# Routed-output scatter-add: completion waits of the two accumulating row DMAs of each expert tile

A Trainium2 kernel in raw Bass, reviewed for correctness before it was run.

## The reference

~~~python
import numpy as np
import jax
import jax.numpy as jnp
def _softmax(x, axis=-1):
    return jax.nn.softmax(x, axis=axis)
def _gelu(x):
    return jax.nn.gelu(x, approximate=True)
def _silu(x):
    return jax.nn.silu(x)
def _sigmoid(x):
    return jax.nn.sigmoid(x)
def _layernorm(x, axis=-1, eps=1e-05):
    m = jnp.mean(x, axis=axis, keepdims=True)
    v = jnp.var(x, axis=axis, keepdims=True)
    return (x - m) / jnp.sqrt(v + eps)
def _scatter_add(tgt, idx, src, axis=0):
    return tgt.at[idx].add(src)
def _segment_sum(src, seg, n):
    return jax.ops.segment_sum(src, seg, n)
kernel_name = 'mk_sandwich_d1_jaxref_r4_043234'
def setup_inputs(seed: int=0):
    np.random.seed(seed)
    _w = jnp.asarray
    def _L0_attn_setup():
        import jax, jax.numpy as jnp
        import numpy as np
        D_MODEL = 256
        N_HEADS = 32
        HEAD_DIM = D_MODEL // N_HEADS
        EPS = 1e-05
        key = jax.random.key(seed)
        ks = jax.random.split(key, 6)
        B, S = (2, 512)
        scale = 1.0 / np.sqrt(D_MODEL)
        return {'x': jax.random.normal(ks[0], (B, S, D_MODEL), dtype=jnp.float32), 'Wqkv_w': jax.random.normal(ks[1], (3 * D_MODEL, D_MODEL), dtype=jnp.float32) * scale, 'Wqkv_b': jax.random.normal(ks[2], (3 * D_MODEL,), dtype=jnp.float32) * 0.01, 'gn_w': jnp.ones((D_MODEL,), dtype=jnp.float32), 'gn_b': jnp.zeros((D_MODEL,), dtype=jnp.float32), 'out_w': jax.random.normal(ks[3], (D_MODEL, D_MODEL), dtype=jnp.float32) * scale, 'out_b': jax.random.normal(ks[4], (D_MODEL,), dtype=jnp.float32) * 0.01}
    _L0_attn_in = _L0_attn_setup()
    def _L0_ffn_setup():
        import jax, jax.numpy as jnp
        import numpy as np
        TOP_K = 2
        def _ffn(x, gw, uw, dw):
            return jax.nn.silu(x @ gw.T) * (x @ uw.T) @ dw.T
        key = jax.random.key(seed)
        ks = jax.random.split(key, 8)
        w = lambda k, shape: jax.random.normal(k, shape, jnp.float32) * 0.02
        return dict(x=jax.random.normal(ks[0], (4, 512, 256), jnp.float32), gate_w=w(ks[1], (8, 256)), expert_gate=w(ks[2], (8, 704, 256)), expert_up=w(ks[3], (8, 704, 256)), expert_down=w(ks[4], (8, 256, 704)), shared_gate=w(ks[5], (704, 256)), shared_up=w(ks[6], (704, 256)), shared_down=w(ks[7], (256, 704)))
    _L0_ffn_in = _L0_ffn_setup()
    _d = {'L0_attn_x': _L0_attn_in['x'], 'L0_attn_Wqkv_w': _L0_attn_in['Wqkv_w'], 'L0_attn_Wqkv_b': _L0_attn_in['Wqkv_b'], 'L0_attn_gn_w': _L0_attn_in['gn_w'], 'L0_attn_gn_b': _L0_attn_in['gn_b'], 'L0_attn_out_w': _L0_attn_in['out_w'], 'L0_attn_out_b': _L0_attn_in['out_b'], 'L0_ffn_gate_w': _L0_ffn_in['gate_w'], 'L0_ffn_expert_gate': _L0_ffn_in['expert_gate'], 'L0_ffn_expert_up': _L0_ffn_in['expert_up'], 'L0_ffn_expert_down': _L0_ffn_in['expert_down'], 'L0_ffn_shared_gate': _L0_ffn_in['shared_gate'], 'L0_ffn_shared_up': _L0_ffn_in['shared_up'], 'L0_ffn_shared_down': _L0_ffn_in['shared_down']}
    _x0 = _d['L0_attn_x']
    _d['L0_attn_x'] = jax.random.normal(jax.random.fold_in(jax.random.key(seed), 1), (8, 512, 256), dtype=_x0.dtype)
    del _x0
    return _d
def reference(L0_attn_x, L0_attn_Wqkv_w, L0_attn_Wqkv_b, L0_attn_gn_w, L0_attn_gn_b, L0_attn_out_w, L0_attn_out_b, L0_ffn_gate_w, L0_ffn_expert_gate, L0_ffn_expert_up, L0_ffn_expert_down, L0_ffn_shared_gate, L0_ffn_shared_up, L0_ffn_shared_down):
    def _L0_attn_ref(x, Wqkv_w, Wqkv_b, gn_w, gn_b, out_w, out_b):
        import jax, jax.numpy as jnp
        import numpy as np
        D_MODEL = 256
        N_HEADS = 32
        HEAD_DIM = D_MODEL // N_HEADS
        EPS = 1e-05
        B, S, Dm = x.shape
        H, Dh = (N_HEADS, HEAD_DIM)
        qkv = x @ Wqkv_w.T + Wqkv_b
        qkv = qkv.reshape(B, S, 3, H, Dh)
        q, k, v = (qkv[:, :, 0], qkv[:, :, 1], qkv[:, :, 2])
        a = jnp.einsum('bthd,bshd->bhts', q, k)
        ctx = jnp.einsum('bhts,bshd->bthd', a, v)
        g = ctx.transpose(0, 2, 3, 1)
        mean = g.mean(axis=(2, 3), keepdims=True)
        var = ((g - mean) ** 2).mean(axis=(2, 3), keepdims=True)
        gh = (g - mean) * jax.lax.rsqrt(var + EPS)
        gh = gh * gn_w.reshape(H, Dh, 1) + gn_b.reshape(H, Dh, 1)
        ctx = gh.transpose(0, 3, 1, 2).reshape(B, S, Dm)
        return ctx @ out_w.T + out_b
    def _L0_ffn_ref(x, gate_w, expert_gate, expert_up, expert_down, shared_gate, shared_up, shared_down):
        import jax, jax.numpy as jnp
        import numpy as np
        TOP_K = 2
        def _ffn(x, gw, uw, dw):
            return jax.nn.silu(x @ gw.T) * (x @ uw.T) @ dw.T
        B, S, H = x.shape
        xf = x.reshape(-1, H)
        T = xf.shape[0]
        E = expert_gate.shape[0]
        shared = _ffn(xf, shared_gate, shared_up, shared_down)
        logits = xf @ gate_w.T
        probs = jax.nn.softmax(logits, axis=-1)
        topw, topi = jax.lax.top_k(probs, TOP_K)
        topw = topw / (topw.sum(-1, keepdims=True) + 1e-20)
        comb = jnp.zeros((T, E), xf.dtype).at[jnp.arange(T)[:, None], topi].add(topw)
        def body(acc, ws):
            gw, uw, dw, wcol = ws
            return (acc + _ffn(xf, gw, uw, dw) * wcol[:, None], None)
        routed, _ = jax.lax.scan(body, jnp.zeros_like(xf), (expert_gate, expert_up, expert_down, comb.T))
        return (shared + routed).reshape(B, S, H)
    x = L0_attn_x
    x = x + _layernorm(_L0_attn_ref(_layernorm(x, axis=-1), L0_attn_Wqkv_w, L0_attn_Wqkv_b, L0_attn_gn_w, L0_attn_gn_b, L0_attn_out_w, L0_attn_out_b), axis=-1)
    x = x + _layernorm(_L0_ffn_ref(_layernorm(x, axis=-1), L0_ffn_gate_w, L0_ffn_expert_gate, L0_ffn_expert_up, L0_ffn_expert_down, L0_ffn_shared_gate, L0_ffn_shared_up, L0_ffn_shared_down), axis=-1)
    return x
_drawn_inputs = setup_inputs
def setup_inputs(seed=0):
    import zlib
    import numpy as np
    out = dict(_drawn_inputs(seed))
    spreads = {'L0_attn_gn_w': (1.0, 0.2), 'L0_attn_gn_b': (0.0, 0.1)}
    factors = {}
    for name, (base, spread) in spreads.items():
        noise = np.random.default_rng([zlib.crc32(name.encode()), seed]).standard_normal(out[name].shape)
        drawn = base * np.exp(spread * noise) if base else spread * noise
        out[name] = jnp.asarray(drawn.astype(out[name].dtype))
    for name, factor in factors.items():
        out[name] = (out[name] * factor).astype(out[name].dtype)
    return out
~~~

## The kernel before

This version passed the check below.

Parts that the change does not touch are left out, as marked.

~~~python
from contextlib import ExitStack
import concourse.bass as bass
from concourse import mybir
F32 = mybir.dt.float32
F16 = mybir.dt.float16
I32 = mybir.dt.int32
ALU = mybir.AluOpType
ACT = mybir.ActivationFunctionType
AX = mybir.AxisListType
P = 128
B, S, D = 8, 512, 256
HD = 8
TOK = B * S
NT = S // P
KD = D // P
E = 8
F = 704
FC = 6
GU = 2 * F
GJ = GU // P
TW = 256
TT = TW // P
NTILE = 2 * TOK // TW + E - 1
NCOL = NTILE * TT
NTB = TOK // P
EPS = 1e-5
X_SCALE = 2.0 ** 11
SLOT_GU = 2 * KD * GU
SLOT_DN = FC * 2 * D
NSLOT = E + 1
ORDER = [("ln1_stats",), ("G", 0), ("H", 0), ("ctx",), ("ctx_out",), ("G", 1), ("channel_stats",), ("H", 1), ("prep_end", 4), ("G", 2),
# ... lines 32 to 38 left out
FIRST_HALF = ("ln1_stats", "ln1_apply", "turn1", "turn1_out", "q", "q_out", "kv", "kv_out", "state", "state_out")
TAIL = [("G", 0), ("route_probs",), ("H", 0), ("G", 1), ("route_top1",), ("H", 1), ("G", 2), ("D", 0), ("H", 2), ("G", 3), ("D", 1), ("route_top2",), ("H", 3),
# ... lines 41 to 45 left out
KV_USES = [10, 11, 12, 13]
USES_FIRST = [TURN1, TURN1 + 1, QU, QU + 1] + KV_USES + [STATE]
USES_SECOND = [CTX, CTX + 1, GMEAN, GVAR, OUT, OUT + 1, TURN2, TURN2 + 1, LOGIT]
# ... lines 49 to 52 left out
def build(nc, x_in, Wqkv, bqkv, gn_w, gn_b, Wout, bout, gate_w, eg, eu, ed, sg, su, sd, out):
    xf = x_in.rearrange("b s d -> (b s) d")
    of = out.rearrange("b s d -> (b s) d")
    with ExitStack() as ctx:
        def sb(name, cols, dt=F32, parts=P):
            return ctx.enter_context(nc.sbuf_tensor(name, [parts, cols], dt))
        def sem(name):
            return ctx.enter_context(nc.semaphore(name))
        xn2_d = nc.dram_tensor("xn2_d", (TOK, D), F32, kind="Internal").ap()
        x2_d = nc.dram_tensor("x2_d", (TOK, D), F32, kind="Internal").ap()
        acc_d = nc.dram_tensor("acc_d", (TOK + P, D), F32, kind="Internal").ap()
# ... lines 64 to 81 left out
        hT = sb("hT", FC * 2 * TW, F16)
        ysb = sb("ysb", TT * D)
        ident = sb("ident", P)
        mask = sb("mask", P)
# ... lines 86 to 120 left out
        OHB = 4
# ... lines 122 to 128 left out
        idx_s = ones[:, 0:NCOL].bitcast(I32)
        xg = attw[:, 0:1024].rearrange("p (r t d) -> p r t d", r=2, t=TT)
        xt16 = att[:, 0:1024].bitcast(F16).rearrange("p (r h k s) -> p r h k s", r=2, h=2, k=KD)
        GB = 4
        NGRP = B // GB
# ... lines 134 to 137 left out
        ps = [ctx.enter_context(nc.psum_tensor(f"ps{i}", [P, 512], F32)) for i in range(8)]
# ... lines 139 to 208 left out
        yw_made = sem("yw_made")
        scattered = sem("scattered")
        y_added = sem("y_added")
        x2_loaded = [sem(f"x2_loaded{r}") for r in range(4)]
# ... lines 213 to 227 left out
        def scale_of(slot, n, lo=0, hi=P):
            return sc[lo:hi, bass.ds(slot * 4 + n, 1)]
        def passed(eng):
            eng.sem_inc(wait_passed, 1)
        READ = {LOGIT: (logits_made, 1, 1), STATE: (state_made, 1, 1), GMEAN: (gmean_made, 1, 1), GVAR: (gvar_made, 1, 1)}
# ... lines 233 to 238 left out
            return att_ps[n % 2]
        def bank_ready(pe, b, n):
            here = [m for m in uses(b) if m < n and m % 2 == n % 2]
            if not here and isinstance(b, int) and b < 0:
                return
            rnd, m = (b, here[-1]) if here else (b - 1, [m for m in uses(b - 1) if m % 2 == n % 2][-1])
            s, per, count = READ[m]
            pe.wait_ge(s, (rnd + 1 if m in USES_FIRST else rnd) * per + count)
        def use_done(eng, b, n):
            before = 0 if isinstance(b, int) and b < 0 else len(USES_FIRST) + b * (len(USES_FIRST) + len(USES_SECOND))
            eng.wait_ge(att_done, before + uses(b).index(n) + 1)
        def steps(b):
            for step in ORDER:
                kind = step[0]
                prepares = kind in ("prep_max", "prep_scale", "prep")
                if isinstance(b, int) and b < 0 and kind not in FIRST_HALF and not prepares:
                    continue
                if isinstance(b, int) and b <= 0 and kind in ("G", "D", "H", "prep_end"):
                    continue
                if isinstance(b, int) and b == B - 1 and (kind in FIRST_HALF or prepares):
                    continue
                yield step
            if isinstance(b, int) and b < 0:
                for n in range(4, 9):
                    yield "prep", n
        def xg_ps(r):
            return ps[6 + r][:, :].rearrange("p (k s) -> p k s", k=KD)
        GROUPS = [("gu", k, j, min(4, GJ - j)) for k in range(KD) for j in (0, 4, 8)] + [("dn", 0, c, 2) for c in (0, 2, 4)]
        NG = len(GROUPS)
        block = ctx.enter_context(nc.Block())
        @block.sync
        def _(sp):
            sp.dma_start(att[:, 0:1536].rearrange("p (j d) -> p j d", j=6), Wqkv.rearrange("(j p) d -> p j d", p=P)).then_inc(wqkv_staged, 16)
            sp.dma_start(att[:, 1536:2048].rearrange("p (j d) -> p j d", j=2), Wout.rearrange("(j p) d -> p j d", p=P)).then_inc(wqkv_staged, 16)
            sp.dma_start(att[0:E, 2048:2304], gate_w).then_inc(wqkv_staged, 16)
            sp.dma_start(att[0:2, 2304:2432], bqkv[0:D].rearrange("(k p) -> k p", p=P)).then_inc(wqkv_staged, 16)
            sp.dma_start(att[0:2, 2432:2560], gn_w.rearrange("(k p) -> k p", p=P)).then_inc(wqkv_staged, 16)
            sp.dma_start(att[0:2, 2560:2688], gn_b.rearrange("(k p) -> k p", p=P)).then_inc(wqkv_staged, 16)
            sp.dma_start(kvb, bqkv[D:3 * D].rearrange("(o n) -> o n", o=1).to_broadcast([P, 2 * D])).then_inc(setup_loaded, 16)
            sp.dma_start(outb, bout.rearrange("(o n) -> o n", o=1).to_broadcast([P, D])).then_inc(setup_loaded, 16)
            def load_stage(g_src, u_src, d_src, gu, dn):
                n5 = 5 * P
                sp.dma_start(gu[:, 0:5, :], g_src[0:n5].rearrange("(j p) d -> p j d", p=P)).then_inc(stage_loaded, 16)
                sp.dma_start(gu[:, 5:10, :], u_src[0:n5].rearrange("(j p) d -> p j d", p=P)).then_inc(stage_loaded, 16)
                sp.dma_start(gu[0:64, 10, :], g_src[n5:F]).then_inc(stage_loaded, 16)
                sp.dma_start(gu[64:P, 10, :], u_src[n5:F]).then_inc(stage_loaded, 16)
                sp.dma_start(dn[:, :, 0:F], d_src.rearrange("(t p) f -> p t f", p=P)).then_inc(stage_loaded, 16)
                sp.dma_start(dn[:, :, F:F + 64], d_src[:, n5:F].rearrange("(t p) f -> p t f", p=P)).then_inc(stage_loaded, 16)
            def load_expert(e, gu, dn):
                load_stage(eg[bass.ds(e, 1)].rearrange("e f d -> (e f) d"), eu[bass.ds(e, 1)].rearrange("e f d -> (e f) d"),
                           ed[bass.ds(e, 1)].rearrange("e d f -> (e d) f"), gu, dn)
            def load_x(b):
                sp.dma_start(xn, xf[bass.ds(b * S, S), :].rearrange("(t p) d -> p t d", p=P)).then_inc(x_loaded, 16)
            def stage_slot(s):
                sp.wait_ge(prep_turned, s * NG)
                load_expert(s - 1, stg_gu, stg_dn)
            def batch(b):
                if not isinstance(b, int) or b > 0:
                    sp.wait_ge(xn2_stored, b * 16)
                    use_done(sp, b - 1, TURN2 + 1)
                sp.dma_start(xres, xf[bass.ds(b * S, S), :].rearrange("(t p) d -> p t d", p=P)).then_inc(xres_loaded, 16)
                if not isinstance(b, int) or 0 < b < B - 1:
                    stage_slot(b + 1)
                sp.wait_ge(x2_made, b + 1)
                sp.dma_start(x2_d[bass.ds(b * S, S), :].rearrange("(t p) d -> p t d", p=P), xres).then_inc(x2_stored, 16)
                if not isinstance(b, int) or b > 0:
                    store_shared(2 * b - 2)
                sp.wait_ge(xn2_made, b + 1)
                sp.dma_start(xn2_d[bass.ds(b * S, S), :].rearrange("(t p) d -> p t d", p=P), xres).then_inc(xn2_stored, 16)
                if not isinstance(b, int) or b < B - 1:
                    if not isinstance(b, int) or b < B - 2:
                        use_done(sp, b, STATE)
                        load_x(b + 2)
                if not isinstance(b, int) or b > 0:
                    store_shared(2 * b - 1)
            def store_shared(t):
                sp.wait_ge(y_made, (t + 3) * TT)
                sp.dma_start(acc_d[bass.ds(t * TW, TW), :].rearrange("(t p) d -> p t d", p=P),
                             ysb[:, :].rearrange("p (t d) -> p t d", t=TT)).then_inc(y_stored, 16)
            sp.dma_start(acc_d[TOK:TOK + P, :], xf[0:P, :]).then_inc(setup_loaded, 16)
            sp.wait_ge(setup_turned, 8)
            load_x(0)
            load_stage(sg, su, sd, stg_gu, stg_dn)
            use_done(sp, -1, STATE)
            load_x(1)
            stage_slot(1)
            batch(0)
            with sp.Fori(1, B - 2) as b:
                batch(b)
            batch(B - 2)
            batch(B - 1)
            sp.wait_ge(x2_stored, B * 16)
            sp.wait_ge(xn2_stored, B * 16)
            sp.wait_ge(xhl_made, B * KD)
            sp.wait_ge(logits_made, B)
            sp.wait_ge(prep_lo, B * NG)
            load_expert(E - 1, last_gu, last_dn)
            for u in range(2):
                store_shared(2 * B - 2 + u)
            def load_rows(arr, src, loaded):
                for n in range(B):
                    if n >= GB:
                        sp.wait_ge(loaded[n - GB], 16)
                    sp.dma_start(arr[:, n], src[n * S:(n + 1) * S, :].rearrange("(t p) d -> p t d", p=P)).then_inc(loaded[n % GB], 16)
            sp.wait_ge(dn_done, FC * (2 * B + NTILE + 1))
            load_rows(x2_rows, x2_d, x2_loaded)
            sp.wait_ge(scattered, 16 * TT * NTILE)
            load_rows(y_rows, acc_d, acc_loaded)
            with sp.Fori(0, B) as n:
                sp.wait_ge(out_made, n + 1)
                sp.dma_start(of[bass.ds(n * S, S), :].rearrange("(t p) d -> p t d", p=P), rows_of(x2_rows, 0, n)).then_inc(out_stored, 16)
            sp.wait_ge(out_stored, 16 * B)
        @block.gpsimd
        def _(pool):
            g = nc.gpsimd
            g.memset(ident[:, :], 0.0).then_inc(link_p, 1)
            g.memset(ones[:, :], 1.0).then_inc(link_p, 1)
            g.memset(upper[:, :], 1.0).then_inc(link_p, 1)
            g.memset(mask[:, :], 1.0).then_inc(link_p, 1)
            g.memset(mhalf[:, :], -0.5).then_inc(link_p, 1)
            g.iota(iota_i, pattern=[[1, P]], base=0, channel_multiplier=0).then_inc(link_p, 1)
            pool.wait_ge(link_p, 6)
            g.affine_select(out=ident[:, :], in_=ident[:, :], compare_op=ALU.not_equal, fill=1.0, base=0,
                            pattern=[[-1, P]], channel_multiplier=1).then_inc(const_made, 1)
            g.affine_select(out=upper[:, :], in_=upper[:, :], compare_op=ALU.is_gt, fill=0.0, base=0,
                            pattern=[[1, P]], channel_multiplier=-1).then_inc(const_made, 1)
            m3 = mask[:, :].rearrange("p (h c) -> p h c", c=HD)
            g.affine_select(out=m3, in_=m3, compare_op=ALU.is_ge, fill=0.0, base=0,
                            pattern=[[-HD, P // HD], [0, HD]], channel_multiplier=1).then_inc(link_p, 1)
            pool.wait_ge(link_p, 7)
            g.affine_select(out=m3, in_=m3, compare_op=ALU.is_ge, fill=0.0, base=HD - 1,
                            pattern=[[HD, P // HD], [0, HD]], channel_multiplier=-1).then_inc(const_made, 1)
            g.tensor_copy(iota[:, :], iota_i).then_inc(const_made, 1)
            g.iota(lohi_i[:, 0:NTB], pattern=[[P, NTB]], base=0, channel_multiplier=1).then_inc(link_p, 1)
            g.iota(posi[:, 0:E], pattern=[[-1, E]], base=E, channel_multiplier=0).then_inc(link_p, 1)
            pool.wait_ge(link_p, 9)
            g.tensor_copy(tokf[:, :], lohi_i[:, 0:NTB]).then_inc(const_made, 1)
            g.tensor_copy(rev[:, :], posi[:, 0:E]).then_inc(const_made, 1)
            def root(n, b, cols):
                pool.wait_ge(ve_made[n], b + 1)
                g.tensor_tensor(rstd[n][:, 0:cols], ve[n][:, 0:cols], mhalf[:, 0:cols], ALU.pow).then_inc(rstd_made[n], 1)
            def prep_scale(s):
                pool.wait_ge(max_made, 4 * s + 4)
                passed(pool)
                g.partition_all_reduce(mxa[:, :], mx[:, :], P, bass.bass_isa.ReduceOp.max).then_inc(maxall_made, 1)
            def batch(b):
                for step in steps(b):
                    if step[0] == "ln1_stats":
                        root(LN1, b + 1, NT)
                    if step[0] == "prep_scale":
                        prep_scale(b + 1)
                    if step[0] == "ctx_norm":
                        root(GN, b, KD)
                    if step[0] == "lno_stats":
                        root(LNO, b, NT)
                    if step[0] == "x2":
                        root(LN2, b, NT)
            batch(-1)
            batch(0)
            with pool.Fori(1, B - 1) as b:
                batch(b)
            batch(B - 1)
            pool.wait_ge(onehot_ready, 1)
            def remainders(j, h, first):
                if not first:
                    pool.wait_ge(onehot_lo_made, j - 1)
                g.tensor_copy(lo_col[:, 2 * h:2 * h + 2], lof.rearrange("p (m j) -> p m j", m=2)[:, :, bass.ds(j, 1)]).then_inc(lo_col_made, 1)
                pool.wait_ge(lo_col_made, j + 1)
                if not first:
                    pool.wait_ge(onehot_used, j - 1)
                passed(pool)
                for m in range(2):
                    ins = g.tensor_scalar(oh_lo[:, 2 * h + m, :], iota[:, :], lo_col[:, 2 * h + m:2 * h + m + 1], None, ALU.is_equal)
                ins.then_inc(onehot_lo_made, 1)
            remainders(0, 0, True)
            remainders(1, 1, True)
            with pool.Fori(1, NTB // 2) as jj:
                remainders(2 * jj, 0, False)
                remainders(2 * jj + 1, 1, False)
            prep_scale(B)
            pool.wait_ge(idx_made, 2)
            pool.wait_ge(xn2_stored, B * 16)
            def gather_x(i, r, first):
                if not first:
                    pool.wait_ge(xg_turned, i - 1)
                    pool.wait_ge(xg_loaded[r], 16 * (i - r))
                g.tensor_copy(idxc[:, 2 * r:2 * r + 2], idx[:, bass.ds(i * TT, TT)]).then_inc(idxc_made, 1)
                pool.wait_ge(idxc_made, i + 1)
                passed(pool)
                for t in range(TT):
                    g.indirect_dma_start(xg[:, r, t, :], None, xn2_d,
                                         bass.IndirectOffsetOnAxis(ap=idxc[:, 2 * r + t:2 * r + t + 1], axis=0)).then_inc(xg_loaded[r], 16)
            def scatter(i, after=True):
                pool.wait_ge(y_made, (2 * B + i + 3) * TT)
                g.tensor_copy(idxc[:, 4:6], idx_s[:, bass.ds(i * TT, TT)]).then_inc(idxs_made, 1)
                pool.wait_ge(idxs_made, i + 1)
                passed(pool)
                for t in range(TT):
                    g.indirect_dma_start(acc_d, bass.IndirectOffsetOnAxis(ap=idxc[:, 4 + t:5 + t], axis=0), ysb[:, t * D:(t + 1) * D], None,
                                         compute_op=ALU.add).then_inc(scattered, 16)
                    pool.wait_ge(scattered, 16 * (TT * i + t + 1))
                    passed(pool)
                pool.sem_inc(y_added, 1)
            gather_x(0, 0, True)
            gather_x(1, 1, True)
            pool.wait_ge(y_stored, 16 * (2 * B + 1))
            pool.wait_ge(setup_loaded, 48)
            gather_x(2, 0, False)
            scatter(0)
            with pool.Fori(3, NTILE - 1, 2) as i:
                gather_x(i, 1, False)
                scatter(i - 2)
                gather_x(i + 1, 0, False)
                scatter(i - 1)
            scatter(NTILE - 2)
            scatter(NTILE - 1)
        @block.scalar
        def _(act):
            a = nc.scalar
            act.sem_inc(y_made, 2 * TT)
            act.sem_inc(y_stored, 16)
            act.sem_inc(y_added, 1)
            for n in range(8):
                act.wait_ge(setup_turned, n + 1)
                src = att_bank(n)
                if n < 6:
                    k, j = n // 3, 2 * (n % 3)
                    a.copy(wqkvT[:, k, j * P:(j + 2) * P], src[:, 0:256]).then_inc(setup_copied, 1)
                elif n == 6:
                    a.copy(attw[:, 1536:2048], src[:, :]).then_inc(setup_copied, 1)
                else:
                    a.copy(gateT[:, :], src[:, 0:16]).then_inc(link_v, 1)
                    a.copy(colv[:, 0:6], src[:, 16:22]).then_inc(setup_copied, 1)
            def gate_up(t, c, slot):
                q = t * FC + c
                act.wait_ge(gu_done, q + 1)
                passed(act)
                if c < FC - 1:
                    a.activation(silu[:, c % 2 * TW:(c % 2 + 1) * TW], gu_ps[c % 2][:, 0:TW], ACT.Silu,
                                 scale=scale_of(slot, 0)).then_inc(silu_made, 1)
                else:
                    a.activation(silu[64:P, TW:2 * TW], gu_ps[1][0:64, 0:TW], ACT.Silu,
                                 scale=scale_of(slot, 0, 0, 64)).then_inc(silu_made, 1)
            def hidden_hi(t, c):
                q = t * FC + c
                act.wait_ge(h_made, q + 3)
                act.wait_ge(dn_done, q + 1)
                h = hf[:, c % 2 * TW:(c % 2 + 1) * TW]
                o = hT[:, c * 2 * TW:c * 2 * TW + TW]
                if c < FC - 1:
                    a.copy(o, h).then_inc(hi_made, 1)
                else:
                    a.copy(o[0:64], h[64:P])
                    a.copy(o[64:P], h[64:P]).then_inc(hi_made, 1)
            def y_out(t, u, slot, routed=None):
                act.wait_ge(dn_done, FC + (t + 1) * FC)
                if routed is None:
                    act.wait_ge(y_stored, 16 * (t + 1))
                else:
                    act.wait_ge(y_added, routed + 1)
                    act.wait_ge(yw_made, routed + 1)
                passed(act)
                for tt in range(TT):
                    by = scale_of(slot, 2) if routed is None else yw[:, tt:tt + 1]
                    ins = a.activation(ysb[:, tt * D:(tt + 1) * D], y_bank(u, tt), ACT.Copy, scale=by)
                    ins.then_inc(y_made, 1)
            def ffn_step(kind, n, t0, slot):
                t, c = t0 + n // FC, n % FC
                if kind == "H":
                    gate_up(t, c, slot)
                    if n > 0:
                        hidden_hi(t0 + (n - 1) // FC, (n - 1) % FC)
                    if n == 2 * FC - 1:
                        hidden_hi(t, c)
                elif kind == "D" and c == FC - 1:
                    y_out(t, 0, slot)
            def prep(s, n):
                what, k, j, w = GROUPS[n]
                act.wait_ge(prep_turned, s * NG + n + 1)
                act.wait_ge(scale_made, s + 1)
                passed(act)
                src = prep_ps[n % 2]
                if what == "gu":
                    a.activation(slot_gu(s, 0, k, j, w), src[:, 0:w * P], ACT.Copy, scale=pw[:, 4:5]).then_inc(prep_hi, 1)
                else:
                    dst = wdn[:, bass.ds(s * SLOT_DN + j * 2 * D, 4 * D)].rearrange("p (c h d) -> p c h d", c=2, h=2)[:, :, 0, :]
                    a.activation(dst, src[:, :].rearrange("p (c d) -> p c d", c=2), ACT.Copy, scale=pw[:, 5:6]).then_inc(prep_hi, 1)
            def batch(b):
                for step in steps(b):
                    kind = step[0]
                    if kind in "GDH":
                        ffn_step(kind, step[1], 2 * b - 2, 0)
                    if kind == "turn1_out":
                        use_done(act, b, TURN1)
                        a.copy(xT[:, 0, :], att_bank(TURN1)[:, :]).then_inc(xT1a_made, 1)
                    if kind == "q_out":
                        for m in range(KD):
                            use_done(act, b, QU + m)
                            a.activation(qT[:, m, :], att_bank(QU + m)[:, :], ACT.Identity, bias=colv[:, m:m + 1]).then_inc(q_made, 1)
                    if kind == "ctx_out":
                        for m in range(KD):
                            use_done(act, b, CTX + m)
                            a.copy(qT[:, m, :], att_bank(CTX + m)[:, :]).then_inc(ctx_made, 1)
                    if kind == "prep":
                        prep(b + 1, step[1])
                    if kind == "prep_end":
                        prep(b, step[1])
                    if kind == "lno_apply":
                        act.wait_ge(nmr_made, b + 1)
                        for t in range(NT):
                            a.activation(orow[:, t, :], orow[:, t, :], ACT.Identity, bias=nmr[:, t:t + 1], scale=rstd[LNO][:, t:t + 1]).then_inc(o_scaled, 1)
                    if kind == "turn2_out":
                        use_done(act, b, TURN2)
                        a.copy(xT[:, 0, :], att_bank(TURN2)[:, :]).then_inc(xT2a_made, 1)
                    if kind == "xhl":
                        act.wait_ge(xT2a_made, b + 1)
                        act.wait_ge(xT2b_made, b + 1)
                        for k in range(KD):
                            if k == 0:
                                wait(act, gu_done, 2 * FC * b)
                            a.activation(xhl_v[:, 0, k, :], xT[:, k, :], ACT.Copy, scale=X_SCALE).then_inc(hi_x_made, 1)
                    if kind == "logits_out":
                        use_done(act, b, LOGIT)
                        a.copy(logits[:, bass.ds(b * NT * E, NT * E)], att_bank(LOGIT)[:, 0:NT * E]).then_inc(logits_made, 1)
            batch(-1)
            batch(0)
            with act.Fori(1, B - 1) as b:
                batch(b)
            batch(B - 1)
            for step in TAIL:
                if step[0] in "GDH":
                    ffn_step(step[0], step[1], 2 * B - 2, 0)
                if step[0] == "prep":
                    prep(B, step[1])
                if step[0] == "route_probs":
                    act.wait_ge(diff_made, 1)
                    a.activation(r_p, r_t, ACT.Exp).then_inc(exp_made, 1)
            act.wait_ge(eid_made, 1)
            def turned_x(i, r):
                act.wait_ge(xg_turned, i + 1)
                a.activation(xt16[:, r, 0], xg_ps(r), ACT.Copy, scale=X_SCALE).then_inc(xt_hi, 1)
            def routed(i, r, slot, before, turn=True):
                t = 2 * B + i
                gate_up(t, 0, slot)
                if before is not None:
                    hidden_hi(t - 1, 5)
                gate_up(t, 1, slot)
                hidden_hi(t, 0)
                gate_up(t, 2, slot)
                hidden_hi(t, 1)
                gate_up(t, 3, slot)
                hidden_hi(t, 2)
                if before is not None:
                    y_out(t - 1, 1 - r, before, i - 1)
                if turn:
                    turned_x(i + 1, 1 - r)
                gate_up(t, 4, slot)
                hidden_hi(t, 3)
                gate_up(t, 5, slot)
                hidden_hi(t, 4)
            turned_x(0, 0)
            slot0 = act.value_load(eid[0:1, 0:1], min_val=1, max_val=E)
            routed(0, 0, slot0, None)
            act.wait_ge(y_stored, 16 * (2 * B + 1))
            with act.Fori(1, NTILE - 2, 2) as i:
                s1 = act.value_load(eid[0:1, bass.ds(i, 1)], min_val=1, max_val=E)
                routed(i, 1, s1, True)
                s2 = act.value_load(eid[0:1, bass.ds(i + 1, 1)], min_val=1, max_val=E)
                routed(i + 1, 0, s2, True)
            s1 = act.value_load(eid[0:1, NTILE - 2:NTILE - 1], min_val=1, max_val=E)
            routed(NTILE - 2, 1, s1, True)
            s2 = act.value_load(eid[0:1, NTILE - 1:NTILE], min_val=1, max_val=E)
            routed(NTILE - 1, 0, s2, True, turn=False)
            hidden_hi(2 * B + NTILE - 1, 5)
            y_out(2 * B + NTILE - 1, 0, None, NTILE - 1)
            def deviation(g, r):
                act.wait_ge(cmb_ve, GB * g + r + 1)
                a.activation(cmb_dev[r], ve[r][:, :], ACT.Sqrt).then_inc(cmb_sd, 1)
            def scaling(g, r):
                act.wait_ge(cmb_nmr, GB * g + r + 1)
                passed(act)
                rows = rows_of(y_rows, g, r)
                for t in range(NT):
                    a.activation(rows[:, t, :], rows[:, t, :], ACT.Identity, bias=cmb_shift[r][:, t:t + 1],
                                 scale=rstd[r][:, t:t + 1]).then_inc(cmb_norm, 1)
            with act.Fori(0, NGRP) as g:
                for r in range(GB):
                    deviation(g, r)
                    scaling(g, r)
        @block.tensor
        def _(pe):
            te = nc.tensor
            pe.sem_inc(dn_done, FC)
            pe.wait_ge(const_made, 6)
            pe.wait_ge(wqkv_staged, 96)
            for n in range(8):
                wait(pe, setup_copied, n - 1)
                dst = att_bank(n)
                if n < 6:
                    k, j = n // 3, 2 * (n % 3)
                    for jj in range(2):
                        src = att[:, (j + jj) * D + k * P:(j + jj) * D + (k + 1) * P]
# ... lines 641 to 667 left out
            def down(t, u, c, slot, tiles_out=2):
                q = t * FC + c
                if c == 0:
                    pe.wait_ge(y_made, (t + tiles_out) * TT)
                pe.wait_ge(lo_made, q + 3)
                for tt in range(TT):
                    def h(hl):
                        at = (c * 2 + hl) * TW + tt * P
# ... lines 676 to 809 left out
            def turn_x(i, r, first):
# ... lines 811 to 813 left out
                for k in range(KD):
                    for t in range(TT):
                        ins = te.transpose(xg_ps(r)[:, k, t * P:(t + 1) * P], xg[:, r, t, k * P:(k + 1) * P], ident[:, :])
                ins.then_inc(xg_turned, 1)
# ... lines 818 to 863 left out
        def _(dve):
# ... lines 865 to 870 left out
            L_FIRST, L_SECOND, L_PREP = 2, 9, 5
# ... lines 872 to 878 left out
            def stats(src, b, n, base):
                for t in range(NT):
                    ins = v.bn_stats(st6[n][:, 6 * t:6 * t + 6], src[:, t, :])
                linked(ins, base)
                passed(dve)
                for t in range(NT):
                    ins = v.bn_aggr(mv[n][:, 2 * t:2 * t + 2], st6[n][:, 6 * t:6 * t + 6])
# ... lines 886 to 943 left out
            def batch(b):
# ... lines 945 to 947 left out
                for step in steps(b):
# ... lines 949 to 977 left out
                    if kind == "channel_stats":
# ... lines 979 to 981 left out
                        linked(ins, base)
                        passed(dve)
                        for m in range(KD):
                            ins = v.bn_aggr(gst[:, 2 * m:2 * m + 2], st6[GN][:, 6 * m:6 * m + 6])
# ... lines 986 to 1153 left out
            def routed(i, r, slot, before, turn=True):
# ... lines 1155 to 1171 left out
                hidden_lo(t, 4)
                dve.wait_ge(y_made, (t + 2) * TT)
                v.tensor_scalar(yw[:, 0:TT], wslot[:, bass.ds(i * TT, TT)], scale_of(slot, 2), None, ALU.mult).then_inc(yw_made, 1)
            turned_x(0, 0)
            slot0 = dve.value_load(eid[0:1, 0:1], min_val=1, max_val=E)
# ... lines 1177 to 1187 left out
            CL = 3
            def group_stats(g, r):
                n = GB * g + r
                dve.wait_ge(acc_loaded[r], 16 * (g + 1))
                passed(dve)
                rows = rows_of(y_rows, g, r)
                for t in range(NT):
                    ins = v.bn_stats(st6[r][:, 6 * t:6 * t + 6], rows[:, t, :])
                ins.then_inc(cmb_link, 1)
                dve.wait_ge(cmb_link, n * CL + 1)
                passed(dve)
                for t in range(NT):
                    ins = v.bn_aggr(mv[r][:, 2 * t:2 * t + 2], st6[r][:, 6 * t:6 * t + 6])
# ... lines 1201 to 1210 left out
            def group_sum(g, r):
                n = GB * g + r
                dve.wait_ge(cmb_norm, NT * (n + 1))
                dve.wait_ge(x2_loaded[r], 16 * (g + 1))
                passed(dve)
                v.tensor_tensor(rows_of(x2_rows, g, r), rows_of(x2_rows, g, r), rows_of(y_rows, g, r), ALU.add).then_inc(out_made, 1)
            with dve.Fori(0, NGRP) as g:
# ... lines 1218 to 1223 left out
_INS = ["L0_attn_x", "L0_attn_Wqkv_w", "L0_attn_Wqkv_b", "L0_attn_gn_w", "L0_attn_gn_b", "L0_attn_out_w", "L0_attn_out_b",
        "L0_ffn_gate_w", "L0_ffn_expert_gate", "L0_ffn_expert_up", "L0_ffn_expert_down", "L0_ffn_shared_gate", "L0_ffn_shared_up",
        "L0_ffn_shared_down"]
def kernel(**inputs):
# ... lines 1228 to 1232 left out
    for name in _INS:
        a = _np.ascontiguousarray(inputs[name])
        arrays[f"in_{name}"] = a
        args.append(nc.dram_tensor(f"in_{name}", a.shape, mybir.dt.from_np(a.dtype), kind="ExternalInput").ap())
    args.append(nc.dram_tensor("out_x", (B, S, D), F32, kind="ExternalOutput").ap())
# ... lines 1238 to 1241 left out
~~~

## The change

Each routed tile of 256 slots is added into `acc_d` by two indirect accumulating DMAs of 128 rows. The change issues both DMAs back to back and waits once for the whole tile, where it used to wait out each DMA's completion. The two columns of a tile belong to one expert, so their tokens differ, and the fixed completion latency is paid once per tile instead of twice. `y_added` is still raised only after both DMAs have landed.

~~~diff
--- before.py
+++ after.py
@@ -435,10 +435,9 @@
                 passed(pool)
                 for t in range(TT):
                     g.indirect_dma_start(acc_d, bass.IndirectOffsetOnAxis(ap=idxc[:, 4 + t:5 + t], axis=0), ysb[:, t * D:(t + 1) * D], None,
                                          compute_op=ALU.add).then_inc(scattered, 16)
-                    pool.wait_ge(scattered, 16 * (TT * i + t + 1))
-                    passed(pool)
+                pool.wait_ge(scattered, 16 * TT * (i + 1))
                 pool.sem_inc(y_added, 1)
             gather_x(0, 0, True)
             gather_x(1, 1, True)
             pool.wait_ge(y_stored, 16 * (2 * B + 1))
~~~

## The check

The check is the build for the chip, then a run in the instruction-level simulator with its race detector on. The run must end, and the outputs must be finite and agree with the reference within bounds. The ways it can end:

A. it passes
B. a data race: two accesses to the same memory (SBUF, PSUM or DRAM) that nothing orders, a PSUM bank conflict among them
C. a semaphore race: a wait that different increments can meet, or an increment or clear that is not ordered with a wait and can change what the wait sees
D. deadlock or hang: instructions wait on each other for ever, whether the build finds the cycle, the simulator stops, or the run times out
E. NaN or inf turns up in an output or on the way
F. wrong values: finite, but they differ from the reference by more than the check allows
G. a read of memory that was never written or still holds another tile's data, or an access out of bounds
H. the build refuses the kernel: no space, an operand or instruction that the hardware rules do not allow, or a check of the builder such as low-precision accumulation
I. the chip stops the program with an error

## The review, before the run

**What changed.** In `scatter(i)`, the wait and `passed(pool)` inside `for t in range(TT)` are gone. One `pool.wait_ge(scattered, 16 * TT * (i + 1))` now follows the loop, so two accumulating DMAs into `acc_d` are in flight together.

**Semaphore counts.** Each tile adds 2 × 16 to `scattered`.
- After tile i the total is 32(i+1), exactly the awaited value, so both DMAs must be complete. No partial mix of increments can meet it.
- The next tile's DMAs are issued only after this wait, so no later increment can stand in.
- The trips are `scatter(0)`, then `Fori(3, 38, 2)` with i = 3..37 covering tiles 1 to 36, then 37 and 38. That is 39 tiles and 1248 = `16 * TT * NTILE`, which SP awaits before `load_rows(y_rows, acc_d, acc_loaded)`. Safe.
- `y_added` starts at 1 and rises once per tile. `y_out` for tile k waits for k+1, meaning all scatters before k. Unchanged, and no new cycle of waits.

**`ysb`.** ACT overwrites it after `act.wait_ge(y_added, routed + 1)`. Pool raises `y_added` after the full wait, so both DMA reads are over. Safe.

**`idxc[:, 4:6]`.** Pool writes it, waits on `idxs_made`, and rewrites it in the next `scatter`, behind the full `scattered` wait. The gathers use columns 0 to 3. Safe.

**Shared rows and setup.** `pool.wait_ge(y_stored, 16 * (2 * B + 1))` and `pool.wait_ge(setup_loaded, 48)` put every plain store to `acc_d`, the extra P rows included, before the first scatter. Safe.

**`acc_d` between the two DMAs of one tile: the least trusted place.** Each DMA reads and writes its destination rows. The removed wait was the only thing between t = 0 and t = 1. Issue from one Pool queue is not an order on completion. The Trainium skill's "DMA: Bandwidth & Descriptors" says DMAs on the same queue are not ordered, and that an accumulate beside another access to the same bytes must wait for the earlier semaphore.

The question is whether the destinations overlap. Real tokens do not: a tile has one expert, and top-2 picks an expert once per token. The padding does.
- There are 39 × 256 = 9984 slots for 8192 assignments, so 1792 are padding.
- `acc_d` has `TOK + P` rows, so there are only 128 spare rows. Their initialisation from `xf[0:P, :]` suggests that padding on partition p goes to row TOK + p. The code that builds `idx_s` is not shown.
- With eight experts the used tiles number between 32 and 39. A mean pad of about 128 per expert gives about 36, which leaves about three wholly empty tiles.
- An empty tile sends 2 × 128 slots into 128 spare rows. Indices unique within each DMA must then repeat across the two columns.

So the same DRAM bytes get two unordered read-modify-writes. A detector that records the whole `acc_d` as each DMA's destination would see the overlap even in full tiles.

**Numerics.** Padding rows are never read back, since `load_rows` reads rows 0 to TOK − 1. A lost add there cannot change the output. Real rows receive their two experts' additions in different tiles, which remain ordered. Wrong values are unlikely, and the spare rows are initialised and in bounds.

**Build.** Instruction forms are unchanged; only a wait and a semaphore increment were removed. No visible line waits on `wait_passed`.

The remaining route to a pass is a detector that treats one queue's DMAs as ordered. `load_rows` waits on `loaded[n - GB]` before reusing a semaphore on the SP queue, so this kernel does not rely on such order elsewhere.

Chances: A 0.29, B 0.64, C 0.02, D 0.01, E 0.01, F 0.02, G 0.005, H 0.003, I 0.002.

Forecast: B

## The result

The version failed with a data race.

~~~text
RaceCondition: Single-core race (core 0)
READ(acc_d) without proper synchronization with prior op WRITE(acc_d) that updates scattered to 400, but this READ only waited on scattered >= 384. Both are SDMA packets (numbered per (queue, engine) ring, over the whole run, in the order their producers registered them): prior is packet #54 on SWDGE queue 0 (qPoolDynamic) engine 7; current is packet #55 on SWDGE queue 0 (qPoolDynamic) engine 7: same ring (engine 7), but no packet from #54 up to (not including) #55 carries DMB, and a bit on the later packet itself orders nothing before it. Remedy: DMB on the earlier packet (or one between them [cut]
Prior Instruction I-535 :  PL DMACopy out=[dt.float32@acc_d_set:[[256, 4224], [1, 256]]] in=[dt.float32@ysb_set:[[512, 128], [1, 256]], dt.int32@idxc_set+4:[[8, 128], [1, 1]], R[Pool_last_index_533]] queue=qPoolDynamic mode=Copy oob_is_err=True cce_op=AluOpType.add single_packet=False ant_dge_precooked=False  update:S[scattered]+=16
Current Instruction I-538 :  PL DMACopy out=[dt.float32@acc_d_set:[[256, 4224], [1, 256]]] in=[dt.float32@ysb_set+256:[[512, 128], [1, 256]], dt.int32@idxc_set+5:[[8, 128], [1, 1]], R[Pool_last_index_536]] queue=qPoolDynamic mode=Copy oob_is_err=True cce_op=AluOpType.add single_packet=False ant_dge_precooked=False  update:S[scattered]+=16
~~~

## The repair

A later version passed the same check. Against the failing version:

~~~diff
--- before.py
+++ after.py
@@ -422,41 +422,41 @@
                 if not first:
                     pool.wait_ge(xg_turned, i - 1)
                     pool.wait_ge(xg_loaded[r], 16 * (i - r))
                 g.tensor_copy(idxc[:, 2 * r:2 * r + 2], idx[:, bass.ds(i * TT, TT)]).then_inc(idxc_made, 1)
                 pool.wait_ge(idxc_made, i + 1)
                 passed(pool)
                 for t in range(TT):
                     g.indirect_dma_start(xg[:, r, t, :], None, xn2_d,
                                          bass.IndirectOffsetOnAxis(ap=idxc[:, 2 * r + t:2 * r + t + 1], axis=0)).then_inc(xg_loaded[r], 16)
-            def scatter(i, after=True):
+            def scatter(i, r, ahead=True):
                 pool.wait_ge(y_made, (2 * B + i + 3) * TT)
                 g.tensor_copy(idxc[:, 4:6], idx_s[:, bass.ds(i * TT, TT)]).then_inc(idxs_made, 1)
                 pool.wait_ge(idxs_made, i + 1)
                 passed(pool)
                 for t in range(TT):
                     g.indirect_dma_start(acc_d, bass.IndirectOffsetOnAxis(ap=idxc[:, 4 + t:5 + t], axis=0), ysb[:, t * D:(t + 1) * D], None,
                                          compute_op=ALU.add).then_inc(scattered, 16)
-                pool.wait_ge(scattered, 16 * TT * (i + 1))
+                    if t == 0 and ahead:
+                        gather_x(i + 3, r, False)
+                    pool.wait_ge(scattered, 16 * (TT * i + t + 1))
+                    passed(pool)
                 pool.sem_inc(y_added, 1)
             gather_x(0, 0, True)
             gather_x(1, 1, True)
             pool.wait_ge(y_stored, 16 * (2 * B + 1))
             pool.wait_ge(setup_loaded, 48)
             gather_x(2, 0, False)
-            scatter(0)
-            with pool.Fori(3, NTILE - 1, 2) as i:
-                gather_x(i, 1, False)
-                scatter(i - 2)
-                gather_x(i + 1, 0, False)
-                scatter(i - 1)
-            scatter(NTILE - 2)
-            scatter(NTILE - 1)
+            with pool.Fori(0, (NTILE - 3) // 2) as pair:
+                scatter(2 * pair, 1)
+                scatter(2 * pair + 1, 0)
+            for i in range(NTILE - 3, NTILE):
+                scatter(i, 0, False)
         @block.scalar
         def _(act):
             a = nc.scalar
             act.sem_inc(y_made, 2 * TT)
             act.sem_inc(y_stored, 16)
             act.sem_inc(y_added, 1)
             for n in range(8):
                 act.wait_ge(setup_turned, n + 1)
                 src = att_bank(n)
~~~

## Which parts matter

Each of these was run through the same check:

- the repair without its part at lines 439 to 439 (from `pool.wait_ge(scattered, 16 * TT * (i + 1))`) of the failing version: deadlocked ("DeadlockException: Deadlock detected! / simulate(): machine quiescent with 7 timeline(s) still parked — deadlock: /   core 0 I-1409: parked on SemWait { wait: SyncWait { sync_type: semaphore, id: 170, ant_name: Some("xg_turned"), wait_mode: sem_ge_reg, wait_value: None, wait_reg: Some("Activation_tmp_1406") }, receive_overhead_ns: 8 }")

## Why

**The fault.** The change took two lines out of the loop in `scatter`, `pool.wait_ge(scattered, 16 * (TT * i + t + 1))` and `passed(pool)`. It put `pool.wait_ge(scattered, 16 * TT * (i + 1))` after the loop. The two accumulating DMAs of a tile, t = 0 and t = 1, are now issued with nothing between them. With `compute_op=ALU.add` each reads its destination rows in `acc_d` and writes them back. The second DMA's read is therefore not ordered after the first one's write.

**The arithmetic of the message.** Each tile adds 32 to `scattered`.
- 384 is 32 × 12, the level after tiles 0 to 11, and the last value Pool had waited for.
- 400 is 16 × 25, which `16 * (TT * i + t + 1)` gives for i = 12 and t = 0. It is the wait that was removed.
- The packet numbers agree. Tile 12 is `scatter(i - 1)` at i = 13, after `gather_x(i + 1, 0, False)` for tile 14. By then 15 gathered tiles and 12 scattered tiles have issued 30 + 24 = 54 DMAs. Counting from zero, tile 12's two DMAs are #54 and #55, one packet per DMA on engine 7's ring.

The tool says that sharing the ring does not help, because no packet from #54 up to #55 carries DMB.

**What is inferred.** Twelve earlier pairs had the same form and raised nothing, though the printed pattern always spans all 4224 rows. So the check seems to follow the rows actually addressed, and tile 12 seems to be the first with a row in both columns. One expert's real tokens differ between columns, so the shared rows are probably the 128 spare rows. A tile that sends more than 128 padding slots there must repeat one. The code that fills `idx_s` is left out, so the rows themselves are not settled.

**The repair.** `pool.wait_ge(scattered, 16 * (TT * i + t + 1))` is back inside the loop. The t = 1 DMA is issued only once the t = 0 DMA has posted its full 16. Only scatters raise `scattered`, and none later is in flight, so the value is exact. This is a cure: the read then follows the landed write. `passed(pool)` returns with it; no run separates the two.

The other lines are not about the race. `gather_x(i + 3, r, False)` now stands between the issue of the t = 0 scatter and the wait for it. The new loops, `Fori(0, (NTILE - 3) // 2)` and the last three tiles with `ahead` false, still scatter all 39 tiles and gather tiles 3 to 38. Undoing the change, with both removed lines back and no gather moved, is also enough, since the version before the change passed.

**The run of a part.** Leaving out the replacement at line 439 drops the inner waits and also the only call that gathers tiles 3 onward. Pool's code then gathers tiles 0, 1 and 2 and afterwards only scatters. In ACT's code, `turned_x(3, 1)` inside `routed(2, ...)` comes before the `y_out` of tile 2, which belongs to `routed(3, ...)`. ACT waits there on `xg_turned` for a turn of tile 3 by PE, and the load for it is never issued. Pool in turn stops in `scatter(2)` on `y_made`, which that later `y_out` would raise. The message shows an ACT wait on `xg_turned`; the tile number is counted from the code. This run stops before tile 12, so it shows that the gather is needed and says nothing about the race.

## On a chip

The unordered pair is a real hazard on a chip. The Trainium skill's "DMA: Bandwidth & Descriptors" says that an accumulate holds nothing between its read and its write, so an addition to the same bytes can be lost even from the same ring. If the shared rows are only the spare rows from `TOK` on, which `load_rows` never reads, the output would not change; that rests on the code shown and on an inference about `idx_s`.

## The review in hindsight

The forecast was right, and the deciding step was "The removed wait was the only thing between t = 0 and t = 1. Issue from one Pool queue is not an order on completion." The tool message says the same of the shared ring.

The account of the overlap was too narrow. "An empty tile sends 2 × 128 slots into 128 spare rows" looks only at wholly empty tiles, yet 400 counts out to tile 12. By the review's own figure at least 32 tiles are used, so tile 12 is not empty if empty tiles come last, an order that the lines shown do not settle. Any tile with more than 128 padding slots must repeat a spare row if its padding goes there, and the review's mean pad of about 128 per expert makes such tiles likely.

The alternative, "A detector that records the whole `acc_d` as each DMA's destination", is not supported, since the pairs of tiles 0 to 11 raised nothing.

## What to carry to other kernels

When a change merges completion waits on accumulating DMAs, list every row that two of them can share, padding rows included, because each one reads its destination before writing it. Issue order on one queue or ring does not order them; a wait for the first one's full semaphore count before the second is issued does. Unique indices within each DMA do not show that two DMAs are disjoint.
